# A change to a kernel

A Trainium2 kernel in Tile for eight cores. Each change is traced through the code before it is run; then its result is given, and at the end why.

## The reference

~~~python
import numpy as np
import jax
import jax.numpy as jnp
def _softmax(x, axis=-1):
    return jax.nn.softmax(x, axis=axis)
def _gelu(x):
    return jax.nn.gelu(x, approximate=True)
def _silu(x):
    return jax.nn.silu(x)
def _sigmoid(x):
    return jax.nn.sigmoid(x)
def _layernorm(x, axis=-1, eps=1e-05):
    m = jnp.mean(x, axis=axis, keepdims=True)
    v = jnp.var(x, axis=axis, keepdims=True)
    return (x - m) / jnp.sqrt(v + eps)
def _scatter_add(tgt, idx, src, axis=0):
    return tgt.at[idx].add(src)
def _segment_sum(src, seg, n):
    return jax.ops.segment_sum(src, seg, n)
kernel_name = 'mk_cond_resid_d2_seqx_r4_062244'
def setup_float32(seed: int=0):
    np.random.seed(seed)
    _w = jnp.asarray
    def _rec_inputs():
        import jax
        import jax.numpy as jnp
        _rk = jax.random.key(0)
        x = -0.000125 + 0.9999 * jax.random.normal(jax.random.fold_in(_rk, 1), (8, 512, 256), jnp.float32)
        _lenS = 512 - jax.random.randint(jax.random.fold_in(_rk, 7), (8,), 0, max(1, 512 // 4) + 1, jnp.int32)
        _lenS2 = 512 - jax.random.randint(jax.random.fold_in(_rk, 8), (8,), 0, max(1, 512 // 4) + 1, jnp.int32)
        cond_1024 = -0.00493535 + 1.00056 * jax.random.normal(jax.random.fold_in(_rk, 11), (8, 256), jnp.float32)
        return (x, cond_1024)
    x, cond_1024 = _rec_inputs()
    def _L0_cond_setup():
        import jax, jax.numpy as jnp
        import numpy as np
        import math
        D = 256
        H = 256
        key = jax.random.key(0)
        k1, k2, k3, k4 = jax.random.split(key, 4)
        x = jax.random.normal(k1, (64, 128, D), dtype=jnp.float32)
        h0 = jax.random.normal(k2, (64, H), dtype=jnp.float32)
        Wx = jax.random.normal(k3, (D, 4 * H), dtype=jnp.float32) / math.sqrt(D)
        Wh = jax.random.normal(k4, (H, 4 * H), dtype=jnp.float32) / math.sqrt(H)
        b = jnp.zeros((4 * H,), dtype=jnp.float32)
        return {'x': x, 'h0': h0, 'Wx': Wx, 'Wh': Wh, 'b': b}
    _L0_cond_all = _L0_cond_setup()
    _L0_cond_in = {k: v for k, v in _L0_cond_all.items() if k in ('Wx', 'Wh', 'b')}
    del _L0_cond_all
    def _L1_cond_setup():
        import jax, jax.numpy as jnp
        import numpy as np
        INPUT_DIM = 256
        LATENT_DIM = 256
        key = jax.random.key(0)
        ks = jax.random.split(key, 8)
        B, T = (64, 128)
        concat_dim = INPUT_DIM + LATENT_DIM
        s = lambda fan_in: 1.0 / np.sqrt(fan_in)
        return {'x': jax.random.normal(ks[0], (B, T, INPUT_DIM), dtype=jnp.float32), 'h0': jax.random.normal(ks[1], (B, LATENT_DIM), dtype=jnp.float32), 'w_W': jax.random.uniform(ks[2], (concat_dim, 2 * LATENT_DIM), jnp.float32, -s(concat_dim), s(concat_dim)), 'w_b': jax.random.uniform(ks[3], (2 * LATENT_DIM,), jnp.float32, -s(concat_dim), s(concat_dim)), 'wx_W': jax.random.uniform(ks[4], (INPUT_DIM, LATENT_DIM), jnp.float32, -s(INPUT_DIM), s(INPUT_DIM)), 'wx_b': jax.random.uniform(ks[5], (LATENT_DIM,), jnp.float32, -s(INPUT_DIM), s(INPUT_DIM)), 'wh_W': jax.random.uniform(ks[6], (LATENT_DIM, LATENT_DIM), jnp.float32, -s(LATENT_DIM), s(LATENT_DIM)), 'wh_b': jax.random.uniform(ks[7], (LATENT_DIM,), jnp.float32, -s(LATENT_DIM), s(LATENT_DIM))}
    _L1_cond_all = _L1_cond_setup()
    _L1_cond_in = {k: v for k, v in _L1_cond_all.items() if k in ('w_W', 'w_b', 'wx_W', 'wx_b', 'wh_W', 'wh_b')}
    del _L1_cond_all
    return {'x': x, 'cond_1024': cond_1024, 'L0_cond_Wx': _L0_cond_in['Wx'], 'L0_cond_Wh': _L0_cond_in['Wh'], 'L0_cond_b': _L0_cond_in['b'], 'L1_cond_w_W': _L1_cond_in['w_W'], 'L1_cond_w_b': _L1_cond_in['w_b'], 'L1_cond_wx_W': _L1_cond_in['wx_W'], 'L1_cond_wx_b': _L1_cond_in['wx_b'], 'L1_cond_wh_W': _L1_cond_in['wh_W'], 'L1_cond_wh_b': _L1_cond_in['wh_b']}
def reference_float32(x, cond_1024, L0_cond_Wx, L0_cond_Wh, L0_cond_b, L1_cond_w_W, L1_cond_w_b, L1_cond_wx_W, L1_cond_wx_b, L1_cond_wh_W, L1_cond_wh_b):
    import jax
    import jax.numpy as jnp
    def _L0_cond_ref(x, h0, Wx, Wh, b):
        import jax, jax.numpy as jnp
        import numpy as np
        import math
        D = 256
        H = 256
        Hdim = h0.shape[1]
        xW = jnp.einsum('ntd,dk->ntk', x, Wx) + b
        c0 = jnp.zeros_like(h0)
        def step(carry, xw_t):
            prev_h, prev_c = carry
            a = xw_t + prev_h @ Wh
            i = jax.nn.sigmoid(a[:, :Hdim])
            f = jax.nn.sigmoid(a[:, Hdim:2 * Hdim])
            o = jax.nn.sigmoid(a[:, 2 * Hdim:3 * Hdim])
            g = jnp.tanh(a[:, 3 * Hdim:])
            next_c = f * prev_c + i * g
            next_h = o * jnp.tanh(next_c)
            return ((next_h, next_c), next_h)
        xW_t = jnp.swapaxes(xW, 0, 1)
        _, hs = jax.lax.scan(step, (h0, c0), xW_t)
        hn = jnp.swapaxes(hs, 0, 1)
        return hn
    def _L1_cond_ref(x, h0, w_W, w_b, wx_W, wx_b, wh_W, wh_b):
        import jax, jax.numpy as jnp
        import numpy as np
        INPUT_DIM = 256
        LATENT_DIM = 256
        xT = jnp.swapaxes(x, 0, 1)
        def step(h, x_t):
            fused = jax.nn.sigmoid(jnp.concatenate([x_t, h], axis=-1) @ w_W + w_b)
            hidden_state, output_state = jnp.split(fused, 2, axis=-1)
            memory_state = x_t @ wx_W + wx_b + hidden_state * (h @ wh_W + wh_b)
            h_new = output_state * h + (1.0 - output_state) * jnp.tanh(memory_state)
            return (h_new, h_new)
        _, hs = jax.lax.scan(step, h0, xT)
        return jnp.swapaxes(hs, 0, 1)
    x = x + _L0_cond_ref(x, cond_1024, L0_cond_Wx, L0_cond_Wh, L0_cond_b)
    x = x + _L1_cond_ref(x, cond_1024, L1_cond_w_W, L1_cond_w_b, L1_cond_wx_W, L1_cond_wx_b, L1_cond_wh_W, L1_cond_wh_b)
    return x
_drawn_inputs = setup_float32
def setup_float32(seed=0):
    import zlib
    import numpy as np
    out = dict(_drawn_inputs(seed))
    spreads = {'L0_cond_b': (0.0, 0.1)}
    factors = {'L1_cond_w_b': 8.0, 'L1_cond_wh_b': 3.902}
    for name, (base, spread) in spreads.items():
        noise = np.random.default_rng([zlib.crc32(name.encode()), seed]).standard_normal(out[name].shape)
        drawn = base * np.exp(spread * noise) if base else spread * noise
        out[name] = jnp.asarray(drawn.astype(out[name].dtype))
    for name, factor in factors.items():
        out[name] = (out[name] * factor).astype(out[name].dtype)
    return out
def setup_inputs():
    return {k: jnp.asarray(v).astype(jnp.bfloat16) for k, v in setup_float32(0).items()}
def reference(**inputs):
    out = reference_float32(**{k: v.astype(jnp.float32) for k, v in inputs.items()})
    return jax.tree.map(lambda v: v.astype(jnp.bfloat16), out)
~~~

## The kernel

This version passes the check below. Lines that stand in the diff are not repeated here, as marked.

~~~python
# ... lines 1 to 5 stand in the diff
I32 = mybir.dt.int32
ACT = mybir.ActivationFunctionType
ALU = mybir.AluOpType
AX = mybir.AxisListType
ET = mybir.EngineType
T, D = 512, 256
# ... lines 12 to 17 stand in the diff
    return {
        "x": (("core_a", "core_b", "hbm"), None, None),
        "cond_1024": (("core_a", "core_b", "hbm"), None),
    }
def kernel(tc, ins, outs):
    nc = tc.nc
    out = outs[0]
    x, cond = ins["x"], ins["cond_1024"]
    with ExitStack() as es:
        pool = es.enter_context(tc.sbuf_pool(name="const", bufs=1))
        sb = es.enter_context(tc.sbuf_pool(name="work", bufs=3))
        ps = es.enter_context(tc.psum_pool(name="ps", bufs=1))
        xt = pool.tile([128, 4, D], BF, name="xt")
        wx0 = pool.tile([128, 2, 1024], BF, name="wx0")
        wh0 = pool.tile([128, 2, 1024], BF, name="wh0")
# ... lines 33 to 80 stand in the diff
            tps = []
            for k in range(2):
                tp = ps.tile([128, 4, 128], BF, name=f"tp{k}", tag="gi"[k])
                for j in range(4):
                    nc.tensor.transpose(tp[:, j], xt[:, j, k * 128:(k + 1) * 128], idt[:])
                tps.append(tp)
            for hs in range(2):
# ... lines 88 to 141 stand in the diff
                    b[gname] = ps.tile([128, 2, N], F32, name=f"p{gname}", tag=gname)
                    m = GATE[gname]
                    inject(b[gname][:], xW[:, s, m:m + 2, :])
# ... lines 145 to 217 stand in the diff
                    if gru:
# ... lines 219 to 313 stand in the diff
~~~

## The check

Each version is built for the chip and then run in the instruction-level simulator with its race detector on. The run must end, and the outputs must be finite and agree with the reference within bounds. A version can fail by a data race, a semaphore race, a deadlock, NaN or inf, wrong values, a read of memory that it has not written, or a refusal by the build. The simulator fills memory that was never written with NaN and refuses most reads of bytes that still belong to an earlier tile. Tile gives a tile its slot at its first write; tiles of one tag take their slots in the order in which the code first writes them, while other ready work may be reordered; a deadlock over slots is found when the kernel is built.

## Change 1, to the kernel above

~~~diff
--- before.py
+++ after.py
@@ -1,5 +1,5 @@
 from contextlib import ExitStack
-from concourse import mybir
+from concourse import bass, mybir
 from concourse.masks import make_identity
 BF = mybir.dt.bfloat16
 F32 = mybir.dt.float32
@@ -12,6 +12,7 @@
 L = 8
 N = T // L
 SWEEPS = 3
+G0 = 3
 TOL = 2.0 ** -8
 GROUPS = [list(range(8))]
 def input_shard_spec():
@@ -33,48 +34,54 @@
         w1 = pool.tile([128, 4, 512], BF, name="w1")
         wx1 = pool.tile([128, 2, 256], BF, name="wx1")
         wh1 = pool.tile([128, 2, 256], BF, name="wh1")
-        rowsA = pool.tile([10, 128], BF, name="rowsA")
+        rowsA = pool.tile([8, 128], BF, name="rowsA")
         rowsB = pool.tile([8, 128], BF, name="rowsB")
+        rowsC = pool.tile([2, 128], BF, name="rowsC")
         idt = pool.tile([128, 128], BF, name="idt")
         make_identity(nc, idt[:])
         warm = pool.tile([128, 1], F32, name="warm")
         zeros = pool.tile([128, 128], BF, name="zeros")
         nc.vector.memset(zeros[:], 0.0)
         nc.vector.memset(warm[:], 0.0)
-        nc.scalar.activation(warm[:], warm[:], ACT.Sigmoid)
-        row = lambda n: ins[n].rearrange("(m p) -> m p", p=128)
+        row = lambda a: a.rearrange("(m p) -> m p", p=128)
         WX = ins["L0_cond_Wx"].rearrange("(k p) m -> p k m", p=128)
-        with tc.manual_schedule(engines={ET.SP}):
+        with tc.manual_schedule(engines={ET.SP, ET.Activation}):
+            nc.scalar.dma_start(out=rowsA[:], in_=row(ins["L0_cond_b"]))
+            nc.scalar.activation(warm[:], warm[:], ACT.Sigmoid)
             nc.sync.dma_start(out=xt[:], in_=x[0].rearrange("(p j) d -> p j d", j=4))
-            nc.sync.dma_start(out=rowsA[0:8, :], in_=row("L0_cond_b"))
+            nc.sync.dma_start(out=wx0[:, :, 512:], in_=WX[:, :, 512:])
             nc.sync.dma_start(out=wx0[:, :, 0:512], in_=WX[:, :, 0:512])
-            nc.sync.dma_start(out=rowsA[8:10, :], in_=cond[0].rearrange("(m p) -> m p", p=128))
-            nc.sync.dma_start(out=wx0[:, :, 512:], in_=WX[:, :, 512:])
             nc.sync.dma_start(out=wh0[:], in_=ins["L0_cond_Wh"].rearrange("(k p) m -> p k m", p=128))
-            nc.sync.dma_start(out=rowsB[0:4, :], in_=row("L1_cond_w_b"))
-            nc.sync.dma_start(out=rowsB[4:6, :], in_=row("L1_cond_wx_b"))
-            nc.sync.dma_start(out=rowsB[6:8, :], in_=row("L1_cond_wh_b"))
+            nc.sync.dma_start(out=rowsC[:], in_=row(cond[0]))
+            nc.sync.dma_start(out=rowsB[0:2, :], in_=row(ins["L1_cond_w_b"])[0:2])
+            nc.sync.dma_start(out=rowsB[2:4, :], in_=row(ins["L1_cond_wh_b"]))
+            nc.sync.dma_start(out=rowsB[4:6, :], in_=row(ins["L1_cond_wx_b"]))
+            nc.sync.dma_start(out=rowsB[6:8, :], in_=row(ins["L1_cond_w_b"])[2:4])
             nc.sync.dma_start(out=w1[:], in_=ins["L1_cond_w_W"].rearrange("(k p) m -> p k m", p=128))
             nc.sync.dma_start(out=wx1[:], in_=ins["L1_cond_wx_W"].rearrange("(k p) m -> p k m", p=128))
             nc.sync.dma_start(out=wh1[:], in_=ins["L1_cond_wh_W"].rearrange("(k p) m -> p k m", p=128))
-        ones = pool.tile([128, 1], F32, name="ones")
+        ones = pool.tile([128, 1], BF, name="ones")
         nc.gpsimd.memset(ones[:], 1.0)
         xT = pool.tile([128, 2, L, N], BF, name="xT")
         xW = pool.tile([128, L, 8, N], BF, name="xW")
-        bA = pool.tile([128, 10], F32, name="bA")
-        bB = pool.tile([128, 8], F32, name="bB")
-        GB = pool.tile([128, 8, N], BF, name="GB")
-        HB = [pool.tile([128, 2, N + 2], BF, name=f"HB{p}") for p in range(SWEEPS + 1)]
-        GH = [pool.tile([128, 2, N + 2], BF, name=f"GH{p}") for p in range(SWEEPS + 1)]
-        CB = [pool.tile([128, 2, N + 2], BF, name=f"CB{p}") for p in range(SWEEPS + 1)]
+        ind = pool.tile([8, 8, 128], BF, name="ind")
+        HB, GH, CB = ([None] + [pool.tile([128, 2, N + 2], BF, name=f"{n}{p}") for p in range(1, SWEEPS + 1)]
+                      for n in ("HB", "GH", "CB"))
         START, END = slice(1, N + 1), slice(2, N + 2)
-        Y = [pool.tile([128, D], BF, name=f"Y{q}") for q in range(4)]
-        every = [pool.tile([128, 8, D], BF, name=f"every{q}") for q in range(4)]
+        Y = [pool.tile([N, D], BF, name=f"Y{s}") for s in range(L)]
+        every = [pool.tile([N, 8, D], BF, name=f"every{s}") for s in range(L)]
+        mx = pool.tile([1, 1], F32, name="mx")
+        mxs = pool.tile([1, 8], F32, name="mxs")
+        sl = lambda m: slice(m * 128, (m + 1) * 128)
+        GATE = {"g": 6, "i": 0, "f": 2, "o": 4}
+        def mm(dst, w, rhs):
+            nc.tensor.matmul(dst, w, rhs, start=False, stop=True, skip_group_check=True)
+        def inject(dst, src, w=None):
+            nc.tensor.matmul(dst, idt[:] if w is None else w, src, start=True, stop=False, skip_group_check=True)
         with tc.manual_schedule(engines={ET.PE, ET.Activation, ET.DVE}):
-            for t in (HB[0], GH[0], CB[0]):
-                nc.vector.memset(t[:, :, 2:], 0.0)
-            for p in range(SWEEPS + 1):
-                nc.vector.memset(CB[p][:, :, 1:2], 0.0)
+            nc.vector.tensor_copy(ind[:], idt[0:8, 0:8].unsqueeze(2).to_broadcast([8, 8, 128]))
+            for p in range(1, SWEEPS + 1):
+                nc.gpsimd.memset(CB[p][:, :, 1:2], 0.0)
             wt = ps.tile([128, 128], F32, name="wt", tag="o")
             for i in range(24):
                 nc.tensor.matmul(wt[:], zeros[:], zeros[:], start=True, stop=True)
@@ -88,54 +95,23 @@
                 for k in range(2):
                     eng = nc.vector.tensor_copy if k == 0 else nc.scalar.copy
                     eng(xT[:, k, hs * 4:hs * 4 + 4, :], tps[k][:].rearrange("p j (c h) -> p h j c", h=2)[:, hs])
-            bt = ps.tile([128, 10], BF, name="bt", tag="f")
-            nc.tensor.transpose(bt[:], rowsA[:], idt[:10, :10])
-            nc.vector.tensor_copy(bA[:], bt[:])
-            for p in range(SWEEPS + 1):
-                nc.gpsimd.tensor_copy(HB[p][:, :, 1:2], bA[:, 8:10].unsqueeze(2))
-                nc.gpsimd.tensor_copy(GH[p][:, :, 1:2], bA[:, 8:10].unsqueeze(2))
-            def x_part(quarter, half, tag, eng):
-                pt = ps.tile([128, 4, 2, N], F32, name="pt", tag=tag)
+            blocks = {}
+            def x_part(quarter, half, tag):
+                pt = blocks[quarter, half] = ps.tile([128, 4, 2, N], F32, name="pt", tag=tag)
+                inject(pt[:], ind[:, 4 * half:4 * half + 4, :], rowsA[:])
                 st = slice(2 * quarter, 2 * quarter + 2)
-                for j in range(4):
-                    m = 4 * half + j
+                for j in (2, 3, 0, 1) if half else range(4):
                     for k in range(2):
-                        nc.tensor.matmul(pt[:, j], wx0[:, k, m * 128:(m + 1) * 128], xT[:, k, st, :],
-                                         start=(k == 0), stop=(k == 1))
-                dst = xW[:, st, 4 * half:4 * half + 4, :]
-                if eng == "v":
-                    nc.vector.tensor_tensor(
-                        dst.rearrange("p s m c -> p m s c").rearrange("p m s c -> p m s c"), pt[:],
-                        bA[:, 4 * half:4 * half + 4].unsqueeze(2).unsqueeze(3).to_broadcast([128, 4, 2, N]), ALU.add)
-                else:
-                    for j in range(4):
-                        m = 4 * half + j
-                        nc.scalar.activation(xW[:, st, m, :], pt[:, j], ACT.Identity, bias=bA[:, m:m + 1])
-            x_part(0, 0, "R", "v")
-            x_part(1, 0, "QP", "s")
-            x_part(0, 1, "z", "v")
-            x_part(1, 1, "t", "v")
-            def gru_bias():
-                bt2 = ps.tile([128, 8], BF, name="bt2", tag="t")
-                nc.tensor.transpose(bt2[:], rowsB[:], idt[:8, :8])
-                nc.vector.tensor_copy(bB[:], bt2[:])
-                for m, col in enumerate((0, 1, 6, 7, 4, 5, 2, 3)):
-                    nc.gpsimd.tensor_copy(GB[:, m], bB[:, col:col + 1].to_broadcast([128, N]))
-            def later(tick):
-                if tick == 0:
-                    gru_bias()
-                    x_part(2, 0, "R", "v")
-                    x_part(2, 1, "QP", "v")
-                elif tick == 1:
-                    x_part(3, 0, "t", "v")
-                elif tick == 2:
-                    x_part(3, 1, "t", "v")
-            def mm(dst, w, rhs):
-                nc.tensor.matmul(dst, w, rhs, start=False, stop=True, skip_group_check=True)
-            def inject(dst, src):
-                nc.tensor.matmul(dst, idt[:], src, start=True, stop=False, skip_group_check=True)
-            sl = lambda m: slice(m * 128, (m + 1) * 128)
-            GATE = {"g": 6, "i": 0, "f": 2, "o": 4}
+                        mm(pt[:, j], wx0[:, k, sl(4 * half + j)], xT[:, k, st, :])
+            def evac(eng, quarter, half, e=slice(0, 2)):
+                dst = xW[:, 2 * quarter + e.start:2 * quarter + e.stop, 4 * half:4 * half + 4, :].rearrange("p s m c -> p m s c")
+                (nc.vector.tensor_copy if eng == "v" else nc.scalar.copy)(dst, blocks[quarter, half][:, :, e, :])
+            def given():
+                ct = ps.tile([128, 2], BF, name="ct", tag="R")
+                nc.tensor.transpose(ct[:], rowsC[:], idt[:2, :2])
+                nc.vector.tensor_copy(HB[1][:, :, 1:2], ct[:].unsqueeze(2))
+                for B in (HB[2], HB[3], GH[1], GH[2], GH[3]):
+                    nc.gpsimd.tensor_copy(B[:, :, 1:2], HB[1][:, :, 1:2])
             def inject_lstm(s):
                 b = {}
                 for gname in "gifo":
@@ -145,73 +121,128 @@
                 return b
             def inject_r():
                 R = ps.tile([128, 2, N], F32, name="R", tag="R")
-                inject(R[:], GB[:, 0:2])
+                inject(R[:], ind[:, 0:2, 0:N], rowsB[:])
                 return R
-            def run(steps, emit_y, extra=None):
-                n = len(steps)
-                banks = inject_lstm(steps[0][0])
-                x2 = pend = R = None
-                for tick in range(n + 1):
-                    lstm, gru = tick < n, tick > 0
+            tile = lambda name: sb.tile([128, 2, N], BF, name=name)
+            steps = []
+            st = (None, None, None)
+            for p in range(SWEEPS):
+                if p > 0:
+                    st = tuple(B[p][:, :, START] for B in (HB, CB, GH))
+                for s in range(L):
+                    if s == L - 1:
+                        new = tuple(B[p + 1][:, :, END] for B in (HB, CB, GH))
+                    else:
+                        new = tuple(tile(n)[:] for n in ("hn", "cn", "gn"))
+                    if p == 0 and s < G0:
+                        new = (new[0], new[1], None)
+                    steps.append((s, st, new, p == SWEEPS - 1, p > 0 or s >= G0))
+                    st = new
+            cnt = [None]
+            def gap(d, *srcs):
+                for i, B in srcs:
+                    dd = sb.tile([128, 2, N - 1], BF, name="dd")
+                    d2 = sb.tile([128, 2, N - 1], BF, name="d2")
+                    nc.vector.tensor_tensor(dd[:], B[SWEEPS - 1][:, :, 2:N + 1], B[SWEEPS][:, :, 2:N + 1], ALU.subtract)
+                    nc.vector.tensor_tensor(d2[:], dd[:], dd[:], ALU.mult)
+                    for k in range(2):
+                        nc.tensor.matmul(d[:, i], ones[:], d2[:, k], start=(k == 0), stop=(k == 1), skip_group_check=True)
+            def send(cc, s):
+                inc = cc.remote_dma_broadcast_einops(every[s][:], Y[s][:], remote_sem=cc.sems[s], repeat="R p d -> S p R d")
+                cc.wait_inc(cc.sems[s], inc, acquire=[every[s][:]])
+                nc.sync.dma_start(out=out.rearrange("r (c s) d -> s c r d", s=L)[s], in_=every[s][:])
+            x_part(0, 1, "QP")
+            x_part(0, 0, "R")
+            x_part(1, 0, "z")
+            x_part(1, 1, "t")
+            nt = len(steps)
+            with tc.collective(replica_groups=GROUPS, shared_outs=[e[:] for e in every] + [mxs[:]], sems=L + 1) as cc:
+                banks = x2 = pend = R = None
+                for tick in range(nt + 1):
+                    lstm = tick < nt
+                    gru = tick > 0 and steps[tick - 1][4]
+                    last = not lstm
                     if lstm:
-                        s, (h, c), (hn, cn), _, _, _ = steps[tick]
-                        for gname in "gifo":
-                            for m in range(2):
-                                for k in range(2):
-                                    mm(banks[gname][:, m], wh0[:, k, sl(GATE[gname] + m)], h[:, k])
+                        s, (h, c, _), (hn, cn, _), _, _ = steps[tick]
+                        if h is None:
+                            bank = lambda n: blocks[0, GATE[n] // 4][:, GATE[n] % 4:GATE[n] % 4 + 2, 0, :]
+                            names = "gio"
+                        else:
+                            bank = lambda n: banks[n][:]
+                            names = "gifo"
+                            for n in names:
+                                for m in range(2):
+                                    for k in range(2):
+                                        mm(banks[n][:, m], wh0[:, k, sl(GATE[n] + m)], h[:, k])
                         gt = {}
-                        for gname in "gifo":
-                            gt[gname] = sb.tile([128, 2, N], BF, name=f"s{gname}")
-                            nc.scalar.activation(gt[gname][:], banks[gname][:], ACT.Tanh if gname == "g" else ACT.Sigmoid)
+                        for n in names:
+                            gt[n] = tile(f"s{n}")
+                            nc.scalar.activation(gt[n][:], bank(n), ACT.Tanh if n == "g" else ACT.Sigmoid)
                     if pend is not None:
                         pend()
                         pend = None
+                    if tick == 0:
+                        evac("v", 0, 1, slice(1, 2))
                     if lstm:
-                        t1 = sb.tile([128, 2, N], BF, name="t1")
-                        t2 = sb.tile([128, 2, N], BF, name="t2")
-                        nc.vector.tensor_tensor(t1[:], gt["i"][:], gt["g"][:], ALU.mult)
-                        nc.vector.tensor_tensor(t2[:], gt["f"][:], c, ALU.mult)
-                        nc.vector.tensor_tensor(cn, t1[:], t2[:], ALU.add)
+                        if c is None:
+                            nc.vector.tensor_tensor(cn, gt["i"][:], gt["g"][:], ALU.mult)
+                        else:
+                            t1, t2 = tile("t1"), tile("t2")
+                            nc.vector.tensor_tensor(t1[:], gt["i"][:], gt["g"][:], ALU.mult)
+                            nc.vector.tensor_tensor(t2[:], gt["f"][:], c, ALU.mult)
+                            nc.vector.tensor_tensor(cn, t1[:], t2[:], ALU.add)
+                    if tick == 0:
+                        evac("v", 0, 0, slice(1, 2))
+                    elif tick == 1:
+                        evac("v", 0, 0, slice(0, 1))
+                    elif tick == 3:
+                        given()
                     if gru:
-                        s1, _, _, g, gn, y = steps[tick - 1]
+                        s1, (_, _, g), (_, _, gn), emit, _ = steps[tick - 1]
                         if R is None:
                             R = inject_r()
                         for m in range(2):
                             for k in range(2):
                                 mm(R[:, m], w1[:, k, sl(m)], x2[:, k])
                         QP = ps.tile([128, 4, N], F32, name="QP", tag="QP")
-                        inject(QP[:], GB[:, 2:6])
+                        inject(QP[:], ind[:, 2:6, 0:N], rowsB[:])
                         for m in range(2):
                             for k in range(2):
                                 mm(QP[:, 2 + m], wx1[:, k, sl(m)], x2[:, k])
                         Z = ps.tile([128, 2, N], F32, name="Z", tag="z")
-                        inject(Z[:], GB[:, 6:8])
-                        for m in range(2):
-                            for k in range(2):
-                                mm(R[:, m], w1[:, 2 + k, sl(m)], g[:, k])
-                        for m in range(2):
-                            for k in range(2):
-                                mm(QP[:, m], wh1[:, k, sl(m)], g[:, k])
+                        inject(Z[:], ind[:, 6:8, 0:N], rowsB[:])
+                        if g is not None:
+                            for m in range(2):
+                                for k in range(2):
+                                    mm(R[:, m], w1[:, 2 + k, sl(m)], g[:, k])
+                            for m in range(2):
+                                for k in range(2):
+                                    mm(QP[:, m], wh1[:, k, sl(m)], g[:, k])
                         for m in range(2):
                             for k in range(2):
                                 mm(Z[:, m], w1[:, k, sl(2 + m)], x2[:, k])
-                        for m in range(2):
-                            for k in range(2):
-                                mm(Z[:, m], w1[:, 2 + k, sl(2 + m)], g[:, k])
-                        rr = sb.tile([128, 2, N], BF, name="rr")
+                        if g is not None:
+                            for m in range(2):
+                                for k in range(2):
+                                    mm(Z[:, m], w1[:, 2 + k, sl(2 + m)], g[:, k])
+                        rr = tile("rr")
                         nc.scalar.activation(rr[:], R[:], ACT.Sigmoid)
                         R = None
-                    if extra is not None:
-                        extra(tick)
+                    if last:
+                        cnt[0] = ps.tile([1, 3, N - 1], F32, name="cnt", tag="g")
+                        yt = [ps.tile([N, 128], F32, name=f"yt{k}", tag="ti"[k]) for k in range(2)]
+                        for k in range(2):
+                            nc.tensor.matmul(yt[k][:], x2[:, k], idt[:], start=True, stop=False, skip_group_check=True)
+                        gap(cnt[0], (0, HB))
                     if lstm:
-                        th = sb.tile([128, 2, N], BF, name="th")
+                        th = tile("th")
                         nc.scalar.activation(th[:], cn, ACT.Tanh)
                     if gru:
-                        z = sb.tile([128, 2, N], BF, name="z")
+                        z = tile("z")
                         nc.scalar.activation(z[:], Z[:], ACT.Sigmoid)
-                        rq = sb.tile([128, 2, N], BF, name="rq")
+                        rq = tile("rq")
                         nc.vector.tensor_tensor(rq[:], rr[:], QP[:, 0:2], ALU.mult)
-                    if tick + 1 < n:
+                    if tick + 1 < nt:
                         banks = inject_lstm(steps[tick + 1][0])
                     if lstm and gru:
                         R = inject_r()
@@ -219,95 +250,131 @@
                         mm(QP[:, 2:4], idt[:], rq[:])
                     if lstm:
                         nc.vector.tensor_tensor(hn, gt["o"][:], th[:], ALU.mult)
-                        x2n = sb.tile([128, 2, N], BF, name="x2")
-                        nc.vector.tensor_tensor(x2n[:], xT[:, :, s, :], hn, ALU.add)
+                        if tick + 1 <= nt and steps[tick][4]:
+                            x2n = tile("x2")
+                            nc.vector.tensor_tensor(x2n[:], xT[:, :, s, :], hn, ALU.add)
+                    if tick == 0:
+                        evac("s", 1, 0)
+                        evac("v", 1, 1)
+                        evac("v", 0, 1, slice(0, 1))
+                    elif tick == 1:
+                        x_part(2, 1, "QP")
+                        x_part(2, 0, "R")
+                        evac("s", 2, 1)
+                        evac("v", 2, 0)
+                    elif tick == 2:
+                        x_part(3, 0, "z")
+                        x_part(3, 1, "t")
+                        evac("s", 3, 0)
+                        evac("v", 3, 1)
                     if gru:
-                        tm = sb.tile([128, 2, N], BF, name="tm")
+                        tm = tile("tm")
                         nc.scalar.activation(tm[:], QP[:, 2:4], ACT.Tanh)
-                        u = sb.tile([128, 2, N], BF, name="u")
+                        u = tile("u")
                         nc.vector.tensor_scalar(u[:], z[:], -1.0, 1.0, ALU.mult, ALU.add)
-                        zh = sb.tile([128, 2, N], BF, name="zh")
-                        nc.vector.tensor_tensor(zh[:], z[:], g, ALU.mult)
-                        def pend(u=u, tm=tm, zh=zh, gn=gn, y=y, x2=x2, s1=s1):
-                            ut = sb.tile([128, 2, N], BF, name="ut")
+                        zh = None
+                        if g is not None:
+                            zh = tile("zh")
+                            nc.vector.tensor_tensor(zh[:], z[:], g, ALU.mult)
+                        if last:
+                            for k in range(2):
+                                nc.tensor.matmul(yt[k][:], zh[:, k], idt[:], start=False, stop=False, skip_group_check=True)
+                            gap(cnt[0], (1, CB))
+                        def pend(u=u, tm=tm, zh=zh, gn=gn, x2=x2, s1=s1, emit=emit, last=last):
+                            if zh is None:
+                                nc.vector.tensor_tensor(gn, u[:], tm[:], ALU.mult)
+                                return
+                            ut = tile("ut")
                             nc.vector.tensor_tensor(ut[:], u[:], tm[:], ALU.mult)
+                            if last:
+                                for k in range(2):
+                                    mm(yt[k][:], ut[:, k], idt[:])
                             nc.vector.tensor_tensor(gn, zh[:], ut[:], ALU.add)
-                            if y is not None:
-                                eng = nc.vector if s1 == L - 1 else nc.gpsimd
-                                eng.tensor_tensor(y[:, :, s1 % 2, :], x2[:], gn, ALU.add)
-                    if lstm:
+                            if emit and not last:
+                                y = tile("y")
+                                nc.gpsimd.tensor_tensor(y[:], x2[:], gn, ALU.add)
+                                ys[s1] = y
+                    if tick > 1 and steps[tick - 2][3]:
+                        s2 = steps[tick - 2][0]
+                        tp = ps.tile([N, D], BF, name="tpo", tag="t" if lstm else "f")
+                        for k in range(2):
+                            nc.tensor.transpose(tp[:, k * 128:(k + 1) * 128], ys[s2][:, k], idt[:])
+                        nc.scalar.copy(Y[s2][:], tp[:])
+                        send(cc, s2)
+                    if tick == 0:
+                        ys = {}
+                    if lstm and steps[tick][4]:
                         x2 = x2n
-                    if emit_y is not None and tick > 1:
-                        s2, *_, y2 = steps[tick - 2]
-                        if y2 is not None and s2 % 2 == 1:
-                            emit_y(s2 // 2, y2)
                 pend()
-                if emit_y is not None:
-                    emit_y(steps[-1][0] // 2, steps[-1][-1])
-            def sweep_steps(p, final):
-                h, c, g = HB[p][:, :, START], CB[p][:, :, START], GH[p][:, :, START]
-                res = []
-                for s in range(L):
-                    if s == L - 1:
-                        hn, cn, gn = (B[p + 1][:, :, END] for B in (HB, CB, GH))
-                    else:
-                        hn = sb.tile([128, 2, N], BF, name="hn")[:]
-                        cn = sb.tile([128, 2, N], BF, name="cn")[:]
-                        gn = sb.tile([128, 2, N], BF, name="gn")[:]
-                    if final and s % 2 == 0:
-                        y = sb.tile([128, 2, 2, N], BF, name="y")
-                    res.append((s, (h, c), (hn, cn), g, gn, y if final else None))
-                    h, c, g = hn, cn, gn
-                return res
-            def to_rows(q, y):
-                tp = ps.tile([128, D], BF, name="tpo", tag="t")
                 for k in range(2):
-                    nc.tensor.transpose(tp[:, k * 128:(k + 1) * 128], y[:, k], idt[:])
-                nc.scalar.copy(Y[q][:], tp[:])
-            def store(q):
-                for e in range(2):
-                    nc.sync.dma_start(
-                        out=out.rearrange("r (c q e) d -> q e c r d", q=4, e=2)[q, e],
-                        in_=every[q][e * 64:(e + 1) * 64])
-            with tc.collective(replica_groups=GROUPS, shared_outs=[e[:] for e in every], sems=4) as cc:
-                def send(q, y):
-                    to_rows(q, y)
-                    inc = cc.remote_dma_broadcast_einops(every[q][:], Y[q][:], remote_sem=cc.sems[q], repeat="R p d -> S p R d")
-                    cc.wait_inc(cc.sems[q], inc, acquire=[every[q][:]])
-                    store(q)
-                steps = []
-                for p in range(SWEEPS):
-                    steps += sweep_steps(p, p == SWEEPS - 1)
-                run(steps, send, later)
-            cnt = ps.tile([1, 6, N - 1], F32, name="cnt", tag="QP")
-            for i, B in enumerate((HB, CB, GH)):
-                d = sb.tile([128, 2, N - 1], F32, name="d")
-                d2 = sb.tile([128, 2, N - 1], F32, name="d2")
-                a, b = (B[p][:, :, 2:N + 1] for p in (SWEEPS - 1, SWEEPS))
-                nc.vector.tensor_tensor(d[:], a, b, ALU.subtract)
-                nc.vector.tensor_tensor(d2[:], d[:], d[:], ALU.mult)
-                for k in range(2):
-                    nc.tensor.matmul(cnt[:, 2 * i:2 * i + 1], ones[:], d2[:, k], start=(k == 0), stop=(k == 1), skip_group_check=True)
-            okm = pool.tile([1, 3, N - 1], F32, name="okm")
-            nc.vector.tensor_scalar(okm[:], cnt[:].rearrange("o (a b) c -> o a b c", b=2)[:, :, 0], D * TOL ** 2, None, ALU.is_le)
-            ok = pool.tile([1, 1], F32, name="ok")
-            nc.vector.tensor_reduce(ok[:], okm[:], AX.XY, ALU.min)
-            oks = pool.tile([1, 8], F32, name="oks")
-            with tc.collective(replica_groups=GROUPS, shared_outs=[oks[:]], sems=1) as cc:
-                inc = cc.remote_dma_broadcast_einops(oks[:], ok[:], remote_sem=cc.sems[0], repeat="R p f -> S p (R f)")
-                cc.wait_inc(cc.sems[0], inc, acquire=[oks[:]])
-            okall = pool.tile([1, 1], F32, name="okall")
-            nc.vector.tensor_reduce(okall[:], oks[:], AX.X, ALU.min)
-            oki = pool.tile([1, 1], I32, name="oki")
-            nc.vector.tensor_copy(oki[:], okall[:])
-            v = nc.values_load(oki[0:1, 0:1], min_val=0, max_val=1)
-            with tc.If(v == 0, preferred_fallthrough_block=False):
-                with tc.For_i(0, N - 1, 1):
-                    for B in (HB, CB, GH):
-                        nc.vector.tensor_copy(B[SWEEPS - 1][:, :, 2:], B[SWEEPS][:, :, 2:])
-                    run(sweep_steps(SWEEPS - 1, True), to_rows)
-                with tc.collective(replica_groups=GROUPS, shared_outs=[e[:] for e in every], sems=4) as cc:
-                    for q in range(4):
-                        inc = cc.remote_dma_broadcast_einops(every[q][:], Y[q][:], remote_sem=cc.sems[q], repeat="R p d -> S p R d")
-                        cc.wait_inc(cc.sems[q], inc, acquire=[every[q][:]])
-                        store(q)
+                    nc.scalar.copy(Y[L - 1][:, k * 128:(k + 1) * 128], yt[k][:])
+                send(cc, L - 1)
+                gap(cnt[0], (2, GH))
+                nc.vector.tensor_reduce(mx[:], cnt[0][:], AX.XY, ALU.max)
+                inc = cc.remote_dma_broadcast_einops(mxs[:], mx[:], remote_sem=cc.sems[L], repeat="R p f -> S p (R f)")
+                cc.wait_inc(cc.sems[L], inc, acquire=[mxs[:]])
+            top = pool.tile([1, 1], F32, name="top")
+            nc.vector.tensor_reduce(top[:], mxs[:], AX.X, ALU.max)
+            bad = pool.tile([1, 1], I32, name="bad")
+            nc.vector.tensor_scalar(bad[:], top[:], D * TOL ** 2, None, ALU.is_gt)
+            v = nc.values_load(bad[0:1, 0:1], min_val=0, max_val=1)
+            with tc.If(v != 0, preferred_fallthrough_block=False):
+                xo = pool.tile([128, 2, T], BF, name="xo")
+                wo = pool.tile([128, 8, T], BF, name="wo")
+                yo = pool.tile([128, 2, T], BF, name="yo")
+                nc.vector.tensor_copy(xo[:].rearrange("p k (c s) -> p k s c", s=L), xT[:])
+                for m in range(8):
+                    nc.vector.tensor_copy(wo[:, m].rearrange("p (c s) -> p s c", s=L), xW[:, :, m])
+                one = lambda name, n=2: pool.tile([128, n, 1], BF, name=name)
+                h, c, g = one("h1"), one("c1"), one("g1")
+                nc.vector.tensor_copy(h[:], HB[1][:, :, 1:2])
+                nc.vector.tensor_copy(g[:], HB[1][:, :, 1:2])
+                nc.vector.memset(c[:], 0.0)
+                xi, wi, gs, gg, t1, t2, th, x2, fu, rq, tm, dl, yi = (
+                    one(f"o{i}", n) for i, n in enumerate((2, 8, 6, 2, 2, 2, 2, 2, 4, 2, 2, 2, 2)))
+                with tc.For_i(0, T, 1) as i:
+                    nc.vector.tensor_copy(xi[:], xo[:, :, bass.ds(i, 1)])
+                    nc.vector.tensor_copy(wi[:], wo[:, :, bass.ds(i, 1)])
+                    A = ps.tile([128, 8, 1], F32, name="A", tag="i")
+                    inject(A[:], wi[:])
+                    for m in range(8):
+                        for k in range(2):
+                            mm(A[:, m], wh0[:, k, sl(m)], h[:, k])
+                    nc.scalar.activation(gs[:], A[:, 0:6], ACT.Sigmoid)
+                    nc.scalar.activation(gg[:], A[:, 6:8], ACT.Tanh)
+                    nc.vector.tensor_tensor(t1[:], gs[:, 0:2], gg[:], ALU.mult)
+                    nc.vector.tensor_tensor(t2[:], gs[:, 2:4], c[:], ALU.mult)
+                    nc.vector.tensor_tensor(c[:], t1[:], t2[:], ALU.add)
+                    nc.scalar.activation(th[:], c[:], ACT.Tanh)
+                    nc.vector.tensor_tensor(h[:], gs[:, 4:6], th[:], ALU.mult)
+                    nc.vector.tensor_tensor(x2[:], xi[:], h[:], ALU.add)
+                    G = ps.tile([128, 8, 1], F32, name="G", tag="R")
+                    inject(G[:], ind[:, :, 0:1], rowsB[:])
+                    for m in range(2):
+                        for k in range(2):
+                            mm(G[:, 2 + m], wh1[:, k, sl(m)], g[:, k])
+                            mm(G[:, 4 + m], wx1[:, k, sl(m)], x2[:, k])
+                            for col, wm in ((m, m), (6 + m, 2 + m)):
+                                mm(G[:, col], w1[:, k, sl(wm)], x2[:, k])
+                                mm(G[:, col], w1[:, 2 + k, sl(wm)], g[:, k])
+                    nc.scalar.activation(fu[:, 0:2], G[:, 0:2], ACT.Sigmoid)
+                    nc.scalar.activation(fu[:, 2:4], G[:, 6:8], ACT.Sigmoid)
+                    nc.vector.tensor_tensor(rq[:], fu[:, 0:2], G[:, 2:4], ALU.mult)
+                    mm(G[:, 4:6], idt[:], rq[:])
+                    nc.scalar.activation(tm[:], G[:, 4:6], ACT.Tanh)
+                    nc.vector.tensor_tensor(dl[:], g[:], tm[:], ALU.subtract)
+                    nc.vector.tensor_tensor(dl[:], dl[:], fu[:, 2:4], ALU.mult)
+                    nc.vector.tensor_tensor(g[:], tm[:], dl[:], ALU.add)
+                    nc.vector.tensor_tensor(yi[:], x2[:], g[:], ALU.add)
+                    nc.vector.tensor_copy(yo[:, :, bass.ds(i, 1)], yi[:])
+                again = [pool.tile([128, 8, D], BF, name=f"again{j}") for j in range(4)]
+                for j in range(4):
+                    tp = ps.tile([128, D], BF, name="tp2", tag="t")
+                    for k in range(2):
+                        nc.tensor.transpose(tp[:, k * 128:(k + 1) * 128], yo[:, k, j * 128:(j + 1) * 128], idt[:])
+                    nc.scalar.copy(xt[:, j], tp[:])
+                with tc.collective(replica_groups=GROUPS, shared_outs=[a[:] for a in again], sems=4) as cc:
+                    for j in range(4):
+                        inc = cc.remote_dma_broadcast_einops(again[j][:], xt[:, j], remote_sem=cc.sems[j], repeat="R p d -> S p R d")
+                        cc.wait_inc(cc.sems[j], inc, acquire=[again[j][:]])
+                        nc.sync.dma_start(out=out.rearrange("r (j p) d -> j p r d", j=4)[j], in_=again[j][:])
~~~

### Trace

1. Hunks in order.
- Import of `bass`; `G0 = 3`.
- Loads: `rowsA` [8,128], `rowsC` [2,128], `rowsB` reordered; the `rowsA` load and the warm activation join a manual order on Activation; `ones` becomes BF; `ind` [8,8,128] replaces `bA`, `bB`, `GB`; `HB/GH/CB` keep 1..3; `Y`, `every` become eight tiles of 64 partitions.
- `x_part` injects the bias by matmul; `evac`, `given` are new.
- The loop becomes one 24-step list with optional states, a `cnt` bank (tag g), `yt` banks (tags t, i), and nine semaphores in one collective.
- Fallback: a 512-trip serial loop with PSUM tags i, R, t.

2. Bias injection: is the arithmetic right? `ind[r,m,c]` is `idt[r,m]` broadcast over c, so `rowsA.T @ ind[:, 4*half:4*half+4]` gives bias row 4·half+m on each of 128 columns. The stationary is [8,128] and the moving [8,4,128], both from partition 0, 512 columns, 2048 bytes: one bank exactly. The destination is viewed [128,4,2,64], the source [8,4,128]; element counts agree at 512, but the printed lines do not show whether the builder wants equal dims. `start=True` covers the full bank, so every later `mm` with `start=False` adds.

3. GRU bias order. `rowsB` rows: 0-1 `w_b` first half, 2-3 `wh_b`, 4-5 `wx_b`, 6-7 `w_b` second half. R takes `ind[:, 0:2]`, QP takes 2:6 (wh_b in QP[0:2], wx_b in QP[2:4]), Z takes 6:8. This matches `rq = rr*QP[:,0:2]` and the tanh of `QP[:,2:4]`. The slices of four DMAs fill all eight rows before any read, in Tile's tracking.

4. Tick 0 by hand. Step 0 has `h`, `c`, `g` None. Names "gio": i reads `blocks[0,0][:,0:2,0]`, o reads `blocks[0,1][:,0:2,0]`, g reads `blocks[0,1][:,2:4,0]`. No f is needed since `cn = i*g`; `gt["f"]` is only used where c exists. Then `evac("v",0,1,slice(1,2))` and `evac("v",0,0,slice(1,2))` write `xW[:,1]` for all eight m, before `inject_lstm(steps[1][0])` reads it. Quarter 1 (s=2,3) is evacuated at the end of tick 0, before tick 1 injects step 2. Quarter 2 is evacuated in tick 1, first read in tick 3; quarter 3 in tick 2, first read in tick 5. `xW[:,0]` is completed in ticks 0 and 1, first read in tick 7 for step 8. No unwritten xW bytes are read.

5. Slots of PSUM, one per tag. Tag R: block (0,0), block (2,0) in tick 1 after `evac("v",0,0,slice(0,1))`, `ct` in tick 3 after block (2,0)'s copy, then R in tick 4. Tag QP: block (0,1), fully evacuated in tick 0, then (2,1), then QP. Tag z: (1,0), (3,0), Z. Tag t: (1,1), (3,1), `tpo` for ticks 18 to 23, then `yt[0]`. Could an in-order PE wait on a reader behind it? Each retiring reader is coded before the next writer and depends only on earlier PE work, so no cycle arises.

6. States over the sweeps. Steps 0 to 2 have `gn` None and flag False; step 3 has `g` None, flag True. `x2 = x2n` is set at the end of tick 3, so tick 4 has x2. There `pend` takes the branch `zh is None` and writes `gn = u*tm`. Step 4 reads that gn in tick 5, after `pend()` ran there. Step 7 writes columns 2..65 of HB[1], CB[1], GH[1]. Step 8 reads columns 1..64: column 1 of HB and GH comes from `given()` at tick 3, CB's from `nc.gpsimd.memset`. The removed HB[0] has no reader: `gap` uses indices 2 and 3.

7. Values: chunk 0 in sweep 0 now starts from zero rather than `cond`. Sweep 1 reads the true start from column 1. The other chunks carry memory of the two earlier chunks, less three GRU steps. The weak point is slow forgetting; `gap` compares HB, CB, GH columns 2..64 of sweeps 2 and 3, and a large difference leads to the fallback. The final chunk's end column 65 feeds no later chunk.

8. Work tiles, three slots. hn lives to the next tick; x2 from tick s to the pend two ticks later, where `y` reads it. Three slots suffice. `ys` is made in tick 0; the pend for step 16 runs in tick 18, before the transpose reads `ys[0]`; in tick 24, `ys[6]` is set by the pend at its top.

9. Tick 24. `cnt` takes tag g, last used by step 23's gate, read in tick 23. `yt` takes t and i; `tpo` goes to f because `lstm` is false, avoiding the open t bank. yt accumulates x2 (start), zh, then ut in the last `pend()`, giving x2+gn in rows of 64. cnt's three rows each have their own `start`. Does a later start damage an earlier row? The Trainium skill states that `first_mm` clears written-bits over the bank, not data; finished rows stay. All 3·63 values are written before `tensor_reduce`.

10. Operands. `bad` as I32 from `is_gt` is 0 or 1. `rq` reads one PSUM input only, as the Trainium skill asks of VectorE. GpSimd's `B[:, :, 1:2]` copies are SBUF to SBUF, its source `HB[1]` rather than `ct`.

11. Sends. `every[s]` [64,8,256] and `out.rearrange("r (c s) d -> s c r d")[s]` [64,8,256] agree, and t = 8c+s matches xT's chunk layout. Each of the nine sends has its own semaphore, so no wait is met by another's increments; `mxs` uses `cc.sems[L]`.

12. Fallback. `A` covers 8 columns, gates i,f,o in 0:6 and g in 6:8, as in `GATE`. `G` columns follow rowsB's order. The update tm+(g−tm)·z equals the reference. h, c, g are allocated once outside `For_i`, initialised before it. `again[j]` rows p are t = 128j+p, matching the final DMA. Names `o0..o12`, `h1`, `c1`, `g1` are distinct. The growth is `every` at 8·4096 bytes, wo 8 KiB, again 16 KiB, and smaller tiles such as xo and yo: far under the limit.

13. Forecast. No ordering, slot or indexing fault was found. The riskiest new access is the read of xW[:,1] in tick 0, closed by the two `slice(1, 2)` evacuations coded before `inject_lstm`. What remains is a builder rule on the differently grouped dims of the x_part injection, and sweep accuracy guarded by `gap`. A pass is expected.

Verdict before the run: it passes the check (chance of passing: 74 in 100).

### Result

The version passed the check.

## Why change 1 passed

A near version gave wrong values:

~~~text
AssertionError: relative error 2.403086e-01 > 2e-2
assert 0.24030864903899954 < 0.02
~~~

From that version to this one (the hunks that bear on the fault; 2 others are left out):

~~~diff
--- before.py
+++ after.py
@@ -232,7 +231,7 @@
                     if last:
                         cnt[0] = ps.tile([1, 3, N - 1], F32, name="cnt", tag="g")
-                        yt = ps.tile([N, 2, 128], F32, name="yt", tag="t")
+                        yt = [ps.tile([N, 128], F32, name=f"yt{k}", tag="ti"[k]) for k in range(2)]
                         for k in range(2):
-                            nc.tensor.matmul(yt[:, k], x2[:, k], idt[:], start=True, stop=False, skip_group_check=True)
+                            nc.tensor.matmul(yt[k][:], x2[:, k], idt[:], start=True, stop=False, skip_group_check=True)
                         gap(cnt[0], (0, HB))
                     if lstm:
@@ -280,5 +279,5 @@
                         if last:
                             for k in range(2):
-                                nc.tensor.matmul(yt[:, k], zh[:, k], idt[:], start=False, stop=False, skip_group_check=True)
+                                nc.tensor.matmul(yt[k][:], zh[:, k], idt[:], start=False, stop=False, skip_group_check=True)
                             gap(cnt[0], (1, CB))
                         def pend(u=u, tm=tm, zh=zh, gn=gn, x2=x2, s1=s1, emit=emit, last=last):
@@ -290,5 +289,5 @@
                             if last:
                                 for k in range(2):
-                                    mm(yt[:, k], ut[:, k], idt[:])
+                                    mm(yt[k][:], ut[:, k], idt[:])
                             nc.vector.tensor_tensor(gn, zh[:], ut[:], ALU.add)
                             if emit and not last:
@@ -307,5 +307,7 @@
                         x2 = x2n
                 pend()
-                send(cc, L - 1, yt[:].rearrange("c k d -> c (k d)"), lambda o, i: nc.scalar.copy(o, i))
+                for k in range(2):
+                    nc.scalar.copy(Y[L - 1][:, k * 128:(k + 1) * 128], yt[k][:])
+                send(cc, L - 1)
                 gap(cnt[0], (2, GH))
                 nc.vector.tensor_reduce(mx[:], cnt[0][:], AX.XY, ALU.max)
~~~

The easiest place to break is the last block's output, built by accumulation in PSUM at tick 24. Two groups are open together: x2 is injected for k=0 and k=1 with `start=True`, and zh and ut are added later with `start=False`. The passing line `yt = [ps.tile([N, 128], F32, name=f"yt{k}", tag="ti"[k]) for k in range(2)]` gives each group its own tile, and PSUM tiles are padded to a bank.

The near version used one `yt = ps.tile([N, 2, 128], F32, ...)`: 2·128·4 = 1024 bytes, one bank. The rule, from the Trainium skill's PSUM page, is that a start matmul clears the written-bits of the whole 2 KiB bank on the quadrants it writes, not the data. So k=1's start cleared k=0's bits. The zh matmul for k=0 then overwrote x2 instead of adding, and ut was added to zh alone. Half of the features of block s=7 lost x2.

That is 1/16 of the outputs, finite and wrong, which fits "relative error 2.403086e-01"; the message does not name the elements. The `cnt` rows share a bank safely because each row's group finishes before the next row's start.

On a chip. No chip run of this version is shown, and a pass in the simulator leaves that open.

The trace in hindsight. The forecast was right, but step 9, the deciding step, closes only half of the risk. It accepts the yt accumulation as "giving x2+gn" without asking about the two starts open at once; its bit-clearing rule is applied to `cnt` alone, correctly. Separate tags t and i are noted there, but not as the protection.

Step 12 is false in "the growth is `every` at 8·4096 bytes": the old kernel already had four such tiles, so that buffer grows by 4·4096 = 16384 bytes per partition. Step 7 counts the sweeps from 0, so its "sweeps 2 and 3" is a slip: the buffers with indices 2 and 3 that `gap` compares hold the ends of sweeps 1 and 2.

The pass settles step 2's doubt about the differently grouped dims. Step 13's sweep accuracy is settled for this input only. Step 13 names the tick-0 `xW` read as riskiest; the near version's fault was elsewhere.

To carry over. When a change splits an accumulation into groups started together and added to later, check that no two open groups share a PSUM bank and quadrant: the second start makes the first group's next matmul overwrite.
